# A change to a kernel

A Trainium2 kernel in Tile for eight cores. Each change is traced through the code before it is run; then its result is given, and at the end why.

## The inputs

From the reference program:

~~~python
kernel_name = 'mk_decoder_postln_d1_seqx_r4_5496be'
~~~

The reference program's inputs, by name, type and shape, before any split over the cores:

~~~text
x: bfloat16 [8, 112, 512]
ctx_1024: bfloat16 [8, 375, 256]
L0_attn_wq: bfloat16 [512, 512]
L0_attn_wk: bfloat16 [512, 512]
L0_attn_wv: bfloat16 [512, 512]
L0_attn_wo: bfloat16 [512, 512]
L0_xattn_Wq: bfloat16 [512, 2048]
L0_xattn_Wk: bfloat16 [256, 2048]
L0_xattn_Wv: bfloat16 [256, 2048]
L0_xattn_Wo: bfloat16 [2048, 512]
L0_xattn_gq: bfloat16 [128]
L0_xattn_gk: bfloat16 [128]
L0_ffn_gate_w: bfloat16 [8, 512]
L0_ffn_gate_bias: bfloat16 [8]
L0_ffn_shared_gw: bfloat16 [1408, 512]
L0_ffn_shared_dw: bfloat16 [512, 704]
L0_ffn_up_w: bfloat16 [8, 704, 512]
L0_ffn_down_w: bfloat16 [8, 512, 352]
~~~

## The kernel

This version passes the check below.

~~~python
from contextlib import ExitStack
import concourse.bass as bass
import concourse.tile as tile
from concourse import mybir
from concourse.replica_groups import get_cc_xor_peer_info, get_hbm_peer
F32 = mybir.dt.float32
BF = mybir.dt.bfloat16
U32 = mybir.dt.uint32
ALU = mybir.AluOpType
ACTF = mybir.ActivationFunctionType
AX = mybir.AxisListType
ENG = mybir.EngineType
T = 112
D = 512
H = 16
HD = 32
XD = 128
KV = 375
CD = 256
E_ = 8
EH = 4
HID = 352
HS = 704
KT = [(0, 128), (128, 128), (256, 119)]
NEG = -1.0e30
VG = (0, 1, 2)
NG = (0,)
MESH = ("core_a", "core_b", "hbm")
class Plan:
    LAG = {"PE": 0.2, "ACT": 0.13, "DVE": 0.13, "POOL": 0.2, "DMA": 0.0}
    def __init__(self, caps):
        self.caps, self.steps, self.writers, self.users = caps, [], {}, {}
        self.late = 0.0
    def loaded(self, token, t):
        self.step({"DMA": t}, None, w=(token,))
    def step(self, eng, fn, r=(), w=(), take=(), use=(), spare=0):
        i = len(self.steps)
        deps = {d for tok in r for d in self.writers[tok]}
        for tok in w:
            self.writers.setdefault(tok, []).append(i)
        for b in (*take, *use):
            self.users.setdefault(b, set()).add(i)
        self.steps.append((eng, fn, deps, take, (*take, *use), spare, self.late))
    def emit(self, order, idle_fn):
        engines = {"P": "PE", "A": "ACT", "D": "DVE", "V": "POOL"}
        words = order.split()
        todo = {i for i, (eng, *_) in enumerate(self.steps) if "DMA" not in eng}
        assert sorted(int(w[1:]) for w in words if w != "-") == sorted(todo)
        for w in words:
            if w == "-":
                idle_fn()
            else:
                self.steps[int(w[1:])][1](engines[w[0]])
ORDER = """
P17 P61 D18 P19 P23 P21 D20 D24 D22 P76 P80 D77 P92 A81 P68 A78 D93 P96 A69 D82 P72 D94 A97 P25 A70 D73 D98 A74 P84
D26 P71 P88 A85 P75 P27 D86 A89 D90 P79 P83 P87 A28 P91 P95 P99 P292 P29 A100 D293 P30 P34 P32 D31 P38 D35 A40 D33 P36
P101 D39 A43 P41 D102 D37 V103 A46 P44 D42 - D45 P52 - V104 P53 A49 P47 P119 D48 P111 D120 V106 P50 A112 P107 D121 A51
P54 P152 D108 V105 A113 P55 D109 A153 P127 D56 P123 A128 D58 P135 A124 P57 P115 D129 A125 D136 P59 P146 D60 P110 D116
P114 A147 P62 D137 D117 P162 D63 P154 A163 P131 A64 D155 P150 A132 D65 P118 P122 A151 P160 D133 P66 A161 P126 P158 D67
P165 A159 P257 A166 A167 P168 P130 D259 P134 P138 A169 P172 P170 A139 P195 D173 D171 A258 P140 A196 D174 P260 P178
D141 A197 P156 D179 V144 A261 P198 P200 D157 A175 P180 P264 P262 D181 A199 P271 V145 P148 A176 D265 P207 A149 D182
P202 D263 V143 A184 D177 P226 A183 D266 V142 D203 A267 D185 P269 A227 - - D272 - A268 P186 P229 D270 - A187 - P190
D201 A230 P188 - D273 A228 D191 P209 - D189 P164 A274 D210 P233 P192 A275 D204 D208 P238 A205 D234 P231 P240 A193 D232
P277 P279 A206 D276 P281 D211 D235 P194 D278 A236 D280 D282 A213 D241 P283 A212 D239 P285 D284 A237 P215 D242 D214
D286 P219 A244 P222 P217 D220 A243 P287 D216 D218 P288 A223 D245 P246 D289 P248 A247 P250 D249 P221 A251 D290 P253
D224 P252 A254 P225 D255 P256 P291
"""
def input_shard_spec():
    return {
        "x": (MESH, None, None),
        "ctx_1024": (MESH, None, None),
        "L0_ffn_up_w": ("hbm", None, None),
        "L0_ffn_down_w": ("hbm", None, None),
    }
def kernel(tc, ins, outs):
    nc = tc.nc
    ins = {k: v[tuple(slice(None) for _ in v.shape)] for k, v in ins.items()}
    outs = [o[tuple(slice(None) for _ in o.shape)] for o in outs]
    x_d = ins["x"][0]
    ctx_d = ins["ctx_1024"][0]
    out_d = outs[0]
    with (
        tc.sbuf_pool(name="const", bufs=1) as cp,
        tc.sbuf_pool(name="wts", bufs=1) as wp,
        tc.sbuf_pool(name="act", bufs=1) as ap,
        tc.sbuf_pool(name="work", bufs=2) as kp,
        tc.psum_pool(name="ps", bufs=1) as pp,
        tc.manual_schedule(engines={ENG.PE, ENG.Activation, ENG.DVE, ENG.SP}),
        ExitStack() as stack,
    ):
        def bank(tag, bufs):
            def alloc(shape, dt=F32):
                return pp.tile(shape, dt, tag=tag, bufs=bufs, name="ps_" + tag)
            return alloc
        sc = mm = ac = py = bank("ps", 8)
        mmul = nc.tensor.matmul
        dve, act = nc.vector, nc.scalar
        act.preload_act_table_set("natural_log_exp_and_others")
        load = nc.sync.dma_start
        x_sb = ap.tile([T, D], BF, name="x_sb", tag="x_sb")
        load(out=x_sb[:], in_=x_d)
        ctx_sb = ap.tile([128, 3, CD], BF, name="ctx_sb")
        load(out=ctx_sb[:, 0:2, :], in_=ctx_d[0:256, :].rearrange("(t p) c -> p t c", p=128))
        load(out=ctx_sb[0:119, 2, :], in_=ctx_d[256:375, :])
        w_attn = wp.tile([128, 4, 4, D], BF, name="w_attn", tag="w_attn")
        wT = {n: w_attn[:, i] for i, n in enumerate(("wq", "wk", "wv", "wo"))}
        Wk = wp.tile([128, 2, 2048], BF, name="Wk")
        Wv = wp.tile([128, 2, 2048], BF, name="Wv")
        Wq = wp.tile([128, 4, 2048], BF, name="Wq", tag="Wq")
        big = {"Wk": Wk, "Wv": Wv, "Wq": Wq}
        for n in ("Wk0", "wq", "wk", "wv", "Wq0", "Wk1", "Wv0", "wo", "Wv1", "Wq1", "Wo"):
            if n == "Wo":
                Wo = wp.tile([128, 16, D], BF, name="Wo", tag="w_attn")
                load(out=Wo[:], in_=ins["L0_xattn_Wo"].rearrange("(c p) n -> p c n", p=128))
            elif n in wT:
                load(out=wT[n], in_=ins["L0_attn_" + n], transpose=True)
            else:
                cols = slice(1024 * int(n[2]), 1024 * int(n[2]) + 1024)
                load(out=big[n[:2]][:, :, cols], in_=ins["L0_xattn_" + n[:2]][:, cols].rearrange("(c p) n -> p c n", p=128))
        gwT = wp.tile([128, 4, 2 * HS], BF, name="gwT")
        load(out=gwT[:], in_=ins["L0_ffn_shared_gw"], transpose=True)
        dwT = wp.tile([128, 6, D], BF, name="dwT")
        dw = ins["L0_ffn_shared_dw"]
        load(out=dwT[:, 0:5, :], in_=dw[:, 0:640], transpose=True)
        load(out=dwT[:, 5:6, :], in_=dw[:, 576:704], transpose=True)
        upT = []
        dnT = wp.tile([128, 3, EH * D], BF, name="dnT")
        dsrc = ins["L0_ffn_down_w"].rearrange("e c h -> (e c) h")
        for i in range(2):
            u = wp.tile([128, 4, 2 * HS], BF, name=f"upT{i}", tag="Wq" if i else "upT0")
            load(out=u[:], in_=ins["L0_ffn_up_w"][2 * i:2 * i + 2].rearrange("e h c -> (e h) c"), transpose=True)
            upT += [u[:, :, 0:HS], u[:, :, HS:2 * HS]]
            if i == 0:
                load(out=dnT[:, 0:2, :], in_=dsrc[:, 0:256], transpose=True)
                load(out=dnT[:, 2:3, :], in_=dsrc[:, 224:352], transpose=True)
        warm = cp.tile([128, 512], BF, name="warm")
        dve.memset(warm[:], 0.0)
        ident = cp.tile([128, 128], BF, name="ident")
        dve.memset(ident[:], 0.0)
        nc.gpsimd.affine_select(
            out=ident[:], in_=ident[:], compare_op=ALU.not_equal, fill=1.0, base=0,
            pattern=[[-1, 128]], channel_multiplier=1,
        )
        mq = cp.tile([T, 4, T], BF, name="mq")
        dve.memset(mq[:], 0.0)
        nc.gpsimd.affine_select(
            out=mq[:], in_=mq[:], compare_op=ALU.is_ge, fill=NEG, base=32,
            pattern=[[0, 4], [-1, T]], channel_multiplier=1,
        )
        eps = cp.tile([128, 2], F32, name="eps")
        dve.memset(eps[:, 0:1], 1e-5)
        dve.memset(eps[:, 1:2], 128e-5)
        ones = cp.tile([128, 128], BF, name="ones")
        dve.memset(ones[:], 1.0)
        nm1 = ap.tile([T, H], F32, name="nm1")
        rk = ap.tile([128, 2, 3, 2, 128], BF, name="rk")
        dve.memset(rk[:], 0.0)
        v1 = ap.tile([T, H, HD + 1], BF, name="v1", tag="v1")
        nc.gpsimd.memset(v1[:, :, HD:HD + 1], 1.0)
        gq = cp.tile([128, 1], BF, name="gq")
        gk = cp.tile([128, 1], BF, name="gk")
        nc.gpsimd.dma_start(out=gq[:], in_=ins["L0_xattn_gq"].unsqueeze(1))
        nc.gpsimd.dma_start(out=gk[:], in_=ins["L0_xattn_gk"].unsqueeze(1))
        gate_sb = cp.tile([E_, D], BF, name="gate_sb")
        nc.gpsimd.dma_start(out=gate_sb[:], in_=ins["L0_ffn_gate_w"])
        gbias = cp.tile([T, E_], BF, name="gbias")
        nc.gpsimd.dma_start(out=gbias[:], in_=ins["L0_ffn_gate_bias"].partition_broadcast(T))
        iota8 = cp.tile([T, E_], F32, name="iota8")
        nc.gpsimd.iota(iota8[:], pattern=[[1, E_]], base=0, channel_multiplier=0,
                       allow_small_or_imprecise_dtypes=True)
        g2 = cp.tile([128, 1], F32, name="g2")
        nc.gpsimd.tensor_tensor(out=g2[:], in0=gq[:], in1=gk[:], op=ALU.mult)
        libw = cp.tile([128, 8], BF, name="libw")
        nc.gpsimd.partition_broadcast(libw[:], warm[0:1, 0:8])
        my_e = (dve.partition_id() & 1) * EH
        def keep_warm(p, n):
            for _ in range(n):
                mmul(p[:], warm[:, 0:128], warm[:], start=True, stop=True, skip_group_check=True)
        keep_warm(mm([128, 512]), 8)
        def transposes(p, src, rows, chunks):
            for c in chunks:
                nc.tensor.transpose(p[:, c, :], src[0:rows, c * 128:(c + 1) * 128], ident[0:rows, 0:rows])
        def ln_stats(r):
            st = kp.tile([T, 6], F32, name="st")
            mv = kp.tile([T, 2], F32, name="mv")
            dve.bn_stats(out=st[:], in_=r[:])
            dve.bn_aggr(out=mv[:], in_=st[:])
            return mv
        def ln_rstd(mv):
            rstd = kp.tile([T, 1], F32, name="rstd")
            act.activation(out=rstd[:], in_=mv[:, 1:2], func=ACTF.Ln, bias=eps[0:T, 0:1])
            act.activation(out=rstd[:], in_=rstd[:], func=ACTF.Exp, scale=-0.5)
            return rstd
        def ln_out(o, r, mv, rstd):
            dve.tensor_scalar(out=o, in0=r[:], scalar1=mv[:, 0:1], scalar2=rstd[:], op0=ALU.subtract, op1=ALU.mult)
        def ln_centred(o, r, mv):
            c = ap.tile([T, D], BF, name="centred", tag="v1")
            dve.tensor_scalar(out=c[:], in0=r[:], scalar1=mv[:, 0:1], scalar2=None, op0=ALU.subtract)
            rstd = ln_rstd(mv)
            dve.tensor_scalar(out=o[:], in0=c[:], scalar1=rstd[:], scalar2=None, op0=ALU.mult)
        plan = Plan({"ps": 7, "sq": 6, "sn": 6, "Pn": 3, "PT": 2, "PC": 2, "sqq": 2, "lr": 2})
        for token, at in (
            ("ident", 3.0), ("mq", 3.4), ("gate", 10.0), ("x", 2.9), ("ctx", 3.4), ("wq", 5.4), ("wk", 7.5), ("wv", 9.6),
            ("Wk0", 11.3), ("Wk1", 12.9), ("wo", 14.7), ("Wv0", 16.3), ("Wv1", 17.9), ("Wq0", 21.1), ("Wq1", 24.3), ("Wo", 30.7), ("g2", 8.0),
        ):
            plan.loaded(token, at)
        t_ = {}
        def ps(key):
            return ("ps", key)
        def pe(us, fn, **k):
            plan.step({"PE": us}, lambda e: fn(), **k)
        def on_dve(us, fn, **k):
            plan.step({"DVE": us}, lambda e: fn(), **k)
        def on_act(us, fn, **k):
            plan.step({"ACT": us}, lambda e: fn(), **k)
        def copy(a_us, d_us, out, in_, **k):
            plan.step({"ACT": a_us, "DVE": d_us},
                      lambda e: (act.copy if e == "ACT" else dve.tensor_copy)(out=out(), in_=in_()), **k)
        def new(key, shape, dt=F32):
            t_[key] = mm(shape, dt)
            return t_[key]
        def tile_(name, shape, dt=BF):
            return ap.tile(shape, dt, name=name, tag=name)
        xT = tile_("xT", [128, 4, T])
        pe(0.25, lambda: transposes(new("xT", [128, 4, T], BF), x_sb, T, range(4)), r=("x", "ident"), w=("xT_p",), take=(ps("xT"),))
        on_dve(0.3, lambda: dve.tensor_copy(out=xT[:], in_=t_["xT"][:]), r=("xT_p",), w=("xT",), use=(ps("xT"),))
        ctxT = tile_("ctxT", [128, 2, 384])
        def ctx_T(t, k0, n):
            p = new(f"ctxT{t}", [128, 2, 128], BF)
            for c in range(2):
                nc.tensor.transpose(p[:, c, 0:n], ctx_sb[0:n, t, c * 128:(c + 1) * 128], ident[0:n, 0:n])
        for t, (k0, n) in enumerate(KT):
            pe(0.12, lambda t=t, k0=k0, n=n: ctx_T(t, k0, n), r=("ctx", "ident"), w=(f"ctxT_p{t}",), take=(ps(f"ctxT{t}"),))
            on_dve(0.2, lambda t=t, k0=k0, n=n: dve.tensor_copy(out=ctxT[:, :, k0:k0 + n], in_=t_[f"ctxT{t}"][:, :, 0:n]),
                   r=(f"ctxT_p{t}",), w=("ctxT",), use=(ps(f"ctxT{t}"),))
        qT = tile_("qT", [128, 4, T])
        kT = tile_("kT", [128, 4, T])
        def proj(key, w):
            p = new(key, [128, 4, T])
            for m in range(4):
                for c in range(4):
                    mmul(p[:, m, :], w[:, c, m * 128:(m + 1) * 128], xT[:, c, :], start=(c == 0), stop=(c == 3))
        pe(0.85, lambda: proj("q", wT["wq"]), r=("xT", "wq"), w=("q_p",), take=(ps("q"),))
        on_dve(0.53, lambda: dve.tensor_scalar(out=qT[:], in0=t_["q"][:], scalar1=HD ** -0.5, scalar2=None, op0=ALU.mult),
               r=("q_p",), w=("qT",), use=(ps("q"),))
        pe(0.85, lambda: proj("k", wT["wk"]), r=("xT", "wk"), w=("k_p",), take=(ps("k"),))
        copy(0.42, 0.53, lambda: kT[:], lambda: t_["k"][:], r=("k_p",), w=("kT",), use=(ps("k"),))
        def heads1(key, l, r_, cs, is_):
            for c in cs:
                for i in is_:
                    r = slice(32 * i, 32 * i + 32)
                    mmul(t_[f"{key}{i}"][:, c, :], l[r, c, :], r_[r, c, :], start=(c == 0), stop=False, skip_group_check=True)
        def all_heads():
            for i in range(4):
                new(f"S{i}", [T, 4, T])
            heads1("S", qT, kT, range(4), range(4))
        def shut_q(i):
            mmul(t_[f"S{i}"][:, :, 33:T], ident[0:T, 0:T], mq[:, :, 33:T], start=False, stop=True, skip_group_check=True)
        pe(0.3, all_heads, r=("qT", "kT"), w=("S",), take=tuple(ps(f"S{i}") for i in range(4)))
        for i in range(4):
            pe(0.2, lambda i=i: shut_q(i), r=("S", "mq"), w=(f"Sm{i}",), use=(ps(f"S{i}"),))
            on_dve(0.53, lambda i=i: dve.tensor_reduce(out=nm1[:, 4 * i:4 * i + 4], in_=t_[f"S{i}"][:], axis=AX.X, op=ALU.max, negate=True),
                   r=(f"Sm{i}",), w=(f"nm1{i}",), use=(ps(f"S{i}"),))
        def v_proj():
            p = new("v", [T, D])
            for c in range(4):
                mmul(p[:], xT[:, c, :], wT["wv"][:, c, :], start=(c == 0), stop=(c == 3))
        pe(1.05, v_proj, r=("xT", "wv"), w=("v_p",), take=(ps("v"),))
        copy(0.48, 0.6, lambda: v1[:, :, 0:HD], lambda: t_["v"][:].rearrange("p (h d) -> p h d", h=H), r=("v_p",), w=("v1",), use=(ps("v"),))
        P1 = tile_("P1", [T, 4, 4, T])
        P1T = tile_("P1T", [T, 4, 4, T])
        def numer1(i):
            for c in range(4):
                act.activation(out=P1[:, i, c, :], in_=t_[f"S{i}"][:, c, :], func=ACTF.Exp, bias=nm1[:, 4 * i + c:4 * i + c + 1])
        def p1_T(i):
            p = new(f"PT1{i}", [T, 4, T], BF)
            for c in range(4):
                nc.tensor.transpose(p[:, c, :], P1[:, i, c, :], ident[0:T, 0:T])
        for i in range(4):
            on_act(1.1, lambda i=i: numer1(i), r=(f"nm1{i}",), w=(f"P1n{i}",), use=(ps(f"S{i}"),))
            pe(0.24, lambda i=i: p1_T(i), r=(f"P1n{i}", "ident"), w=(f"P1p{i}",), take=(ps(f"PT1{i}"),))
            copy(0.42, 0.3, lambda i=i: P1T[:, i], lambda i=i: t_[f"PT1{i}"][:], r=(f"P1p{i}",), w=(f"P1{i}",), use=(ps(f"PT1{i}"),))
        o1 = tile_("o1", [T, D])
        o1v = o1[:].rearrange("p (h d) -> p h d", h=H)
        o1T = tile_("o1T", [128, 4, T])
        pv_seen = set()
        def pv1(i):
            if not pv_seen:
                new("po0", [T, 8, HD + 1])
                new("po1", [T, 8, HD + 1])
            for c in range(4):
                h = 4 * c + i
                mmul(t_[f"po{c // 2}"][:, h % 8, :], P1T[:, i, c, :], v1[:, h, :], start=(not pv_seen and c % 2 == 0), stop=(len(pv_seen) == 3),
                     skip_group_check=True)
            pv_seen.add(i)
        for i in range(4):
            po = (ps("po0"), ps("po1"))
            pe(0.2, lambda i=i: pv1(i), r=(f"P1{i}", "v1") + ((f"PV{i - 1}",) if i else ()), w=(f"PV{i}", "PV"),
               **({"use": po} if i else {"take": po}))
        def o1_half(half):
            rs = kp.tile([T, 8, 1], F32, name="rs")
            p = t_[f"po{half}"]
            dve.reciprocal(out=rs[:], in_=p[:, :, HD:HD + 1])
            dve.tensor_tensor(out=o1v[:, 8 * half:8 * half + 8, :], in0=p[:, :, 0:HD],
                              in1=rs[:].to_broadcast([T, 8, HD]), op=ALU.mult)
        for half in range(2):
            on_dve(0.58, lambda half=half: o1_half(half), r=("PV",), w=(f"o1{half}",), use=(ps(f"po{half}"),))
            pe(0.12, lambda half=half: transposes(t_["o1T"] if half else new("o1T", [128, 4, T], BF), o1, T, (2 * half, 2 * half + 1)),
               r=(f"o1{half}",) + (("o1T_p",) if half else ()), w=("o1T_p",), **({"use": (ps("o1T"),)} if half else {"take": (ps("o1T"),)}))
        on_dve(0.3, lambda: dve.tensor_copy(out=o1T[:], in_=t_["o1T"][:]), r=("o1T_p",), w=("o1T",), use=(ps("o1T"),))
        pe(0.28, lambda: mmul(new("y1", [T, D])[:], ident[0:T, 0:T], x_sb[:], start=True, stop=False), r=("x", "ident"), w=("y1i",), take=(ps("y1"),), spare=5)
        def wo1():
            for c in range(4):
                mmul(t_["y1"][:], o1T[:, c, :], wT["wo"][:, c, :], start=False, stop=(c == 3))
        pe(1.05, wo1, r=("o1T", "wo", "y1i"), w=("y1",), use=(ps("y1"),))
        x1b = tile_("x1b", [T, D])
        x1T = tile_("x1T", [128, 4, T])
        on_dve(0.85, lambda: t_.update(mv1=ln_stats(t_["y1"])), r=("y1",), w=("mv1",), use=(ps("y1"),))
        on_act(0.45, lambda: t_.update(rstd1=ln_rstd(t_["mv1"])), r=("mv1",), w=("rstd1",))
        on_dve(0.72, lambda: ln_out(x1b[:], t_["y1"], t_["mv1"], t_["rstd1"]), r=("rstd1", "mv1"), w=("x1b",), use=(ps("y1"),))
        pe(0.25, lambda: transposes(new("x1T", [128, 4, T], BF), x1b, T, range(4)), r=("x1b",), w=("x1T_p",), take=(ps("x1T"),))
        on_dve(0.3, lambda: dve.tensor_copy(out=x1T[:], in_=t_["x1T"][:]), r=("x1T_p",), w=("x1T",), use=(ps("x1T"),))
        k2 = ap.tile([128, H, 384], BF, name="k2", tag="k2")
        rb = [tile_(f"rb{i}", [128, 2, KV]) for i in range(8)]
        def k_proj(h):
            p = new(f"K{h}", [128, KV])
            for c in range(2):
                mmul(p[:], Wk[:, c, h * 128:(h + 1) * 128], ctxT[:, c, 0:KV], start=(c == 0), stop=(c == 1))
        def k_sq(e, h):
            t_[f"sq{h}"] = kp.tile([128, KV], BF, name="sq", bufs=6)
            if e == "DVE":
                dve.tensor_tensor(out=t_[f"sq{h}"][:], in0=k2[:, h, 0:KV], in1=k2[:, h, 0:KV], op=ALU.mult)
            else:
                act.activation(out=t_[f"sq{h}"][:], in_=k2[:, h, 0:KV], func=ACTF.Square)
        def k_ss(h):
            hf, j = divmod(h, 8)
            if f"ss{hf}" not in t_:
                new(f"ss{hf}", [128, 3, 8])
            for t, (k0, n) in enumerate(KT):
                mmul(t_[f"ss{hf}"][0:n, t, j:j + 1], t_[f"sq{h}"][:, k0:k0 + n], ones[:, 0:1], start=True, stop=True, skip_group_check=True)
        def k_rsq(hf):
            lr = kp.tile([128, 3, 8], F32, name="lr")
            for t0, t1, n in ((0, 2, 128), (2, 3, 119)):
                act.activation(out=lr[0:n, t0:t1], in_=t_[f"ss{hf}"][0:n, t0:t1], func=ACTF.Ln, scale=1.0 / XD, bias=eps[0:n, 0:1])
                act.activation(
                    out=rk[0:n, hf, t0:t1].rearrange("p t s (i z) -> p t s i z", i=4)[:, :, :, :, 0:1],
                    in_=lr[0:n, t0:t1].rearrange("p t (i s z) -> p t s i z", s=2, z=1), func=ACTF.Exp, scale=-0.5)
        def k_rT(hf):
            p = new(f"rk{hf}", [128, 2, 384], BF)
            for s in range(2):
                for t, (k0, n) in enumerate(KT):
                    nc.tensor.transpose(p[:, s, k0:k0 + n], rk[0:n, hf, t, s, :], ident[0:n, 0:n])
        rkT = [tile_(f"rkT{hf}", [128, 2, 384]) for hf in range(2)]
        for hf in range(2):
            plan.late = 4.0 * hf
            for h in range(8 * hf, 8 * hf + 8):
                pe(0.4, lambda h=h, hf=hf: k_proj(h), r=("ctxT", f"Wk{hf}"), w=(f"K_p{h}",), take=(ps(f"K{h}"),), spare=2)
                copy(0.36, 0.46, lambda h=h: k2[:, h, 0:KV], lambda h=h: t_[f"K{h}"][:], r=(f"K_p{h}",), w=(f"K{h}",), use=(ps(f"K{h}"),))
                plan.step({"DVE": 0.27, "ACT": 0.5}, lambda e, h=h: k_sq(e, h), r=(f"K{h}",), w=(f"sq{h}",), take=(("sq", h),))
                pe(0.1, lambda h=h: k_ss(h), r=(f"sq{h}",) + ((f"ss{hf}",) if h % 8 else ()), w=(f"ss{hf}",),
                   **({"use": (ps(f"ss{hf}"), ("sq", h))} if h % 8 else {"take": (ps(f"ss{hf}"),), "use": (("sq", h),)}))
            on_act(0.85, lambda hf=hf: k_rsq(hf), r=(f"ss{hf}",), w=(f"rk{hf}",), use=(ps(f"ss{hf}"),))
            pe(0.4, lambda hf=hf: k_rT(hf), r=(f"rk{hf}", "ident"), w=(f"rkT_p{hf}",), take=(ps(f"rk{hf}"),))
            on_dve(0.46, lambda hf=hf: dve.tensor_copy(out=rkT[hf][:, :, 0:KV], in_=t_[f"rk{hf}"][:, :, 0:KV]),
                   r=(f"rkT_p{hf}",), w=(f"rkT{hf}",), use=(ps(f"rk{hf}"),))
            for i in range(4):
                plan.step({"POOL": 1.12}, lambda e, hf=hf, i=i: nc.gpsimd.partition_broadcast(rb[4 * hf + i][:], rkT[hf][32 * i:32 * i + 1, :, 0:KV]),
                          r=(f"rkT{hf}",), w=(f"rb{4 * hf + i}",))
        V = {m: ap.tile([128, 3, 512], BF, name=f"V{m}") for m in VG}
        def v2_proj(m, t):
            k0, n = KT[t]
            p = new(f"V{m}{t}", [128, 512])
            for c in range(2):
                mmul(p[0:n, :], ctxT[:, c, k0:k0 + n], Wv[:, c, 512 * m:512 * m + 512], start=(c == 0), stop=(c == 1))
        for m in VG:
            plan.late = 4.0 * m
            for t, (k0, n) in enumerate(KT):
                pe(0.53, lambda m=m, t=t: v2_proj(m, t), r=("ctxT", f"Wv{m // 2}"), w=(f"V_p{m}{t}",), take=(ps(f"V{m}{t}"),), spare=2)
                copy(0.48, 0.6, lambda m=m, t=t, n=n: V[m][0:n, t, :], lambda m=m, t=t, n=n: t_[f"V{m}{t}"][0:n, :],
                     r=(f"V_p{m}{t}",), w=(f"V{m}",), use=(ps(f"V{m}{t}"),))
        plan.late = 0.0
        def q_proj(g):
            p = new(f"Q{g}", [128, 4, T])
            for j in range(4):
                h = 4 * g + j
                for c in range(4):
                    mmul(p[:, j, :], Wq[:, c, h * 128:(h + 1) * 128], x1T[:, c, :], start=(c == 0), stop=(c == 3))
        def q_sq(g):
            t_[f"sqq{g}"] = kp.tile([128, 4, T], BF, name="sqq")
            act.activation(out=t_[f"sqq{g}"][:], in_=t_[f"Q{g}"][:], func=ACTF.Square)
        def q_gain(e, g):
            t_[f"q2{g}"] = kp.tile([128, 4, T], BF, name="q2", bufs=4)
            if e == "DVE":
                dve.tensor_scalar(out=t_[f"q2{g}"][:], in0=t_[f"Q{g}"][:], scalar1=g2[:], scalar2=None, op0=ALU.mult)
            else:
                act.activation(out=t_[f"q2{g}"][:], in_=t_[f"Q{g}"][:], func=ACTF.Copy, scale=g2[:])
        def q_ss(g):
            p = new(f"qs{g}", [T, 4])
            for j in range(4):
                mmul(p[:, j:j + 1], t_[f"sqq{g}"][:, j, :], ones[:, 0:1], start=True, stop=True, skip_group_check=True)
        def q_rsq(g):
            r = t_[f"rq{g}"] = kp.tile([T, 4], F32, name="rq", bufs=4)
            act.activation(out=r[:], in_=t_[f"qs{g}"][:], func=ACTF.Ln, bias=eps[0:T, 1:2])
            act.activation(out=r[:], in_=r[:], func=ACTF.Exp, scale=-0.5)
        def score(g, j):
            mmul(new(f"X{g}{j}", [T, KV])[:], t_[f"q2{g}"][:, j, :], k2[:, 4 * g + j, 0:KV], start=True, stop=True)
        def score_max(g, j):
            if f"smax{g}" not in t_:
                t_[f"smax{g}"] = kp.tile([T, 4], F32, name="smax", bufs=4)
                t_[f"ssum{g}"] = kp.tile([T, 4], F32, name="ssum", bufs=4)
            t_[f"sn{g}{j}"] = kp.tile([T, KV], F32, name="sn", bufs=6)
            dve.tensor_tensor_reduce(out=t_[f"sn{g}{j}"][:], in0=t_[f"X{g}{j}"][:], in1=rb[2 * g + j // 2][0:T, j % 2, :],
                                     scale=t_[f"rq{g}"][:, j:j + 1], scalar=-3.0e38, op0=ALU.mult, op1=ALU.max,
                                     accum_out=t_[f"smax{g}"][:, j:j + 1])
        def neg(g, jj):
            m = t_[f"smax{g}"][:, 2 * jj:2 * jj + 2]
            dve.tensor_scalar(out=m, in0=m, scalar1=-1.0, scalar2=None, op0=ALU.mult)
        def numer(g, j):
            if f"Pn{g}" not in t_:
                t_[f"Pn{g}"] = kp.tile([T, 4, KV], BF, name="Pn", bufs=3)
            act.activation(out=t_[f"Pn{g}"][:, j, :], in_=t_[f"sn{g}{j}"][:], func=ACTF.Exp, bias=t_[f"smax{g}"][:, j:j + 1],
                           accum_out=t_[f"ssum{g}"][:, j:j + 1])
        def norm(g, jj):
            sl = slice(2 * jj, 2 * jj + 2)
            ssum, P = t_[f"ssum{g}"], t_[f"Pn{g}"]
            dve.reciprocal(out=ssum[:, sl], in_=ssum[:, sl])
            for j in (2 * jj, 2 * jj + 1):
                dve.tensor_scalar(out=P[:, j, :], in0=P[:, j, :], scalar1=ssum[:, j:j + 1], scalar2=None, op0=ALU.mult)
        def inv_sum(g):
            inv = t_[f"inv{g}"] = kp.tile([T, 4], BF, name="inv", bufs=4)
            with nc.allow_low_precision("bf16 weights"):
                dve.reciprocal(out=inv[:], in_=t_[f"ssum{g}"][:])
        def spread(g):
            t_[f"R{g}s"] = kp.tile([128, 4, T], BF, name="Rs")
            p = new(f"R{g}", [128, 4, T])
            for j in range(4):
                mmul(p[:, j, :], t_[f"inv{g}"][:, j:j + 1].to_broadcast([T, 128]), ident[0:T, 0:T], start=(j == 0), stop=(j == 3))
        def p_T(g, t):
            k0, n = KT[t]
            if f"PT{g}" not in t_:
                t_[f"PT{g}"] = kp.tile([128, 3, 4, T], BF, name="PT")
            p = new(f"PTp{g}{t}", [128, 4, T], BF)
            for j in range(4):
                nc.tensor.transpose(p[0:n, j, :], t_[f"Pn{g}"][:, j, k0:k0 + n], ident[0:T, 0:T])
        def o_heads(g):
            p = new(f"O{g}", [128, 4, T])
            for j in range(4):
                for t, (k0, n) in enumerate(KT):
                    mmul(p[:, j, :], V[g][0:n, t, j * 128:(j + 1) * 128], t_[f"PT{g}"][0:n, t, j, :], start=(t == 0), stop=(t == 2))
        def p_ctx(g, cc):
            if f"PC{g}" not in t_:
                t_[f"PC{g}"] = kp.tile([128, 2, 4, T], BF, name="PC")
            p = new(f"PCp{g}{cc}", [128, 4, T])
            for t, (k0, n) in enumerate(KT):
                mmul(p[:], ctx_sb[0:n, t, cc * 128:(cc + 1) * 128], t_[f"PT{g}"][0:n, t], start=(t == 0), stop=(t == 2))
        def o_proj(g):
            p = new(f"O{g}", [128, 4, T])
            for j in range(4):
                h = 4 * g + j
                for cc in range(2):
                    mmul(p[:, j, :], Wv[:, cc, h * 128:(h + 1) * 128], t_[f"PC{g}"][:, cc, j, :], start=(cc == 0), stop=(cc == 1))
        def y_init():
            p = new("y2", [T, D])
            mmul(p[:], ident[0:T, 0:T], x1b[:], start=True, stop=False)
        pe(0.27, y_init, r=("x1b",), w=("y2",), take=(ps("y2"),))
        y_done = []
        def y_add(g):
            y_done.append(g)
            for j in range(4):
                mmul(t_["y2"][:], o2T[g][:, j, :], Wo[:, 4 * g + j, :], start=False, stop=(len(y_done) == 4 and j == 3))
        o2T = [tile_(f"o2T{g}", [128, 4, T]) for g in range(4)]
        for g in range(4):
            plan.late = 4.0 * g
            pe(0.92, lambda g=g: q_proj(g), r=("x1T", f"Wq{g // 2}"), w=(f"Q{g}",), take=(ps(f"Q{g}"),), spare=1)
            on_act(0.42, lambda g=g: q_sq(g), r=(f"Q{g}",), w=(f"sqq{g}",), take=(("sqq", g),), use=(ps(f"Q{g}"),))
            plan.step({"DVE": 0.59, "ACT": 0.52}, lambda e, g=g: q_gain(e, g), r=(f"Q{g}", "g2"), w=(f"q2{g}",), use=(ps(f"Q{g}"),))
            pe(0.15, lambda g=g: q_ss(g), r=(f"sqq{g}",), w=(f"qs{g}",), take=(ps(f"qs{g}"),), use=(("sqq", g),))
            on_act(0.42, lambda g=g: q_rsq(g), r=(f"qs{g}",), w=(f"rq{g}",), use=(ps(f"qs{g}"),))
            for jj in range(2):
                js = (2 * jj, 2 * jj + 1)
                for j in js:
                    pe(0.2, lambda g=g, j=j: score(g, j), r=(f"q2{g}", f"K{4 * g + j}"), w=(f"X{g}{j}",), take=(ps(f"X{g}{j}"),), spare=1)
                    on_dve(0.53, lambda g=g, j=j: score_max(g, j), r=(f"X{g}{j}", f"rq{g}", f"rb{2 * g + jj}"), w=(f"sn{g}{j}", f"sm{g}{jj}"),
                           take=(("sn", (g, j)),), use=(ps(f"X{g}{j}"),))
                on_dve(0.08, lambda g=g, jj=jj: neg(g, jj), r=(f"sm{g}{jj}",), w=(f"nm{g}{jj}",))
                for j in js:
                    first = {"take": (("Pn", g),)} if j == 0 else {}
                    on_act(0.6, lambda g=g, j=j: numer(g, j), r=(f"nm{g}{jj}", f"sn{g}{j}") + ((f"n{g}0",) if j else ()), w=(f"n{g}{jj}",),
                           use=(("sn", (g, j)),) + ((("Pn", g),) if j else ()), **first)
                if g in NG:
                    on_dve(0.66, lambda g=g, jj=jj: norm(g, jj), r=(f"n{g}{jj}",), w=(f"P{g}{jj}",), use=(("Pn", g),))
            if g not in NG:
                on_dve(0.08, lambda g=g: inv_sum(g), r=(f"n{g}0", f"n{g}1"), w=(f"dg{g}",))
            for t, (k0, n) in enumerate(KT):
                first = {"take": (ps(f"PTp{g}{t}"), ("PT", g)), "use": (("Pn", g),)} if t == 0 else {"take": (ps(f"PTp{g}{t}"),), "use": (("Pn", g), ("PT", g))}
                pe(0.24, lambda g=g, t=t: p_T(g, t), r=((f"P{g}0", f"P{g}1") if g in NG else (f"n{g}0", f"n{g}1")) + ((f"PTp{g}0",) if t else ()), w=(f"PTp{g}{t}",), **first)
                copy(0.42, 0.3, lambda g=g, t=t, n=n: t_[f"PT{g}"][0:n, t], lambda g=g, t=t, n=n: t_[f"PTp{g}{t}"][0:n],
                     r=(f"PTp{g}{t}",), w=(f"PT{g}",), use=(ps(f"PTp{g}{t}"), ("PT", g)))
            if g in VG:
                pe(0.69, lambda g=g: o_heads(g), r=(f"PT{g}", f"V{g}"), w=(f"O{g}",), take=(ps(f"O{g}"),), use=(("PT", g),))
            else:
                for cc in range(2):
                    first = {"take": (ps(f"PCp{g}{cc}"), ("PC", g)), "use": (("PT", g),)} if cc == 0 else {"take": (ps(f"PCp{g}{cc}"),), "use": (("PT", g), ("PC", g))}
                    pe(0.69, lambda g=g, cc=cc: p_ctx(g, cc), r=(f"PT{g}", "ctx") + ((f"PCp{g}0",) if cc else ()), w=(f"PCp{g}{cc}",), **first)
                    copy(0.42, 0.53, lambda g=g, cc=cc: t_[f"PC{g}"][:, cc], lambda g=g, cc=cc: t_[f"PCp{g}{cc}"][:],
                         r=(f"PCp{g}{cc}",), w=(f"PC{g}",), use=(ps(f"PCp{g}{cc}"), ("PC", g)))
                pe(0.46, lambda g=g: o_proj(g), r=(f"PC{g}", f"Wv{g // 2}"), w=(f"O{g}",), take=(ps(f"O{g}"),), use=(("PC", g),))
            if g in NG:
                copy(0.42, 0.53, lambda g=g: o2T[g][:], lambda g=g: t_[f"O{g}"][:], r=(f"O{g}",), w=(f"o2T{g}",), use=(ps(f"O{g}"),))
            else:
                pe(0.23, lambda g=g: spread(g), r=(f"dg{g}", f"PTp{g}0"), w=(f"R{g}",), take=(ps(f"R{g}"),))
                copy(0.42, 0.53, lambda g=g: t_[f"R{g}s"][:], lambda g=g: t_[f"R{g}"][:], r=(f"R{g}",), w=(f"R{g}s",), use=(ps(f"R{g}"),))
                on_dve(0.53, lambda g=g: dve.tensor_tensor(out=o2T[g][:], in0=t_[f"O{g}"][:], in1=t_[f"R{g}s"][:], op=ALU.mult),
                       r=(f"O{g}", f"R{g}s"), w=(f"o2T{g}",), use=(ps(f"O{g}"),))
            pe(1.05, lambda g=g: y_add(g), r=(f"o2T{g}", "Wo", "y2"), w=("y2",), use=(ps("y2"),))
        plan.late = 0.0
        gateT = cp.tile([128, 4, E_], BF, name="gateT")
        def gate_T():
            p = new("gate", [128, 4, E_], BF)
            for c in range(4):
                nc.tensor.transpose(p[:, c, :], gate_sb[:, c * 128:(c + 1) * 128], ident[0:E_, 0:E_])
        pe(0.2, gate_T, r=("gate", "ident"), w=("gate_p",), take=(ps("gate"),), spare=4)
        on_dve(0.08, lambda: dve.tensor_copy(out=gateT[:], in_=t_["gate"][:]), r=("gate_p",), use=(ps("gate"),))
        idle_ps = mm([128, 512])
        def idle():
            mmul(idle_ps[:, 0:256], warm[:, 0:128], warm[:, 0:256], start=True, stop=True, skip_group_check=True)
        plan.emit(ORDER, idle)
        py2 = t_["y2"]
        mv2 = ln_stats(py2)
        keep_warm(mm([128, 512]), 8)
        x2b = ap.tile([T, D], BF, name="x2b", tag="o1")
        ln_centred(x2b, py2, mv2)
        act.preload_act_table_set("silu_and_others")
        x2T = ap.tile([128, 4, T], BF, name="x2T")
        for chunks, copy_to in ((range(0, 2), dve.tensor_copy), (range(2, 4), act.copy)):
            p = ac([128, 4, T], BF)
            transposes(p, x2b, T, chunks)
            sl = slice(chunks[0], chunks[-1] + 1)
            copy_to(out=x2T[:, sl, :], in_=p[:, sl, :])
        OTHER = {0: (1, 32), 1: (2, 64), 3: (2, 32)}
        HOME = {0: 256, 1: 288, 3: 256}
        AWAY = {0: 256, 1: 288, 3: 256}
        upC = wp.tile([128, 4, 2, 3, 128], BF, name="upC", tag="Wk")
        C = {0: 0, 1: 1, 3: 2}
        def up_part(copy_to, k, e, lo, hi, h0):
            copy_to(out=upC[:, :, :, C[k], lo:hi],
                    in_=upT[e].rearrange("p c (g h) -> p c g h", g=2)[:, :, :, h0:h0 + hi - lo])
        def pack_early():
            g = nc.gpsimd.tensor_copy
            up_part(g, 0, 0, 32, 128, HOME[0])
            up_part(g, 0, 1, 0, 32, AWAY[0])
            up_part(g, 1, 1, 64, 128, HOME[1])
            for k in (0, 1, 3):
                e, n = OTHER[k]
                g(out=dnT[0:n, 2, k * D:(k + 1) * D], in_=dnT[AWAY[k] - 224:AWAY[k] - 224 + n, 2, e * D:(e + 1) * D])
        def pack_late():
            up_part(dve.tensor_copy, 1, 2, 0, 64, AWAY[1])
            up_part(dve.tensor_copy, 3, 2, 0, 32, AWAY[3])
            up_part(dve.tensor_copy, 3, 3, 32, 128, HOME[3])
        x2Tn = ap.tile([128, 4, T], BF, name="x2Tn")
        got = ap.tile([T, D], BF, name="got", tag="P1")
        every = ap.tile([T, 7, D], BF, name="every", tag="k2")
        nc.gpsimd.memset(every[:], 0.0)
        pack_early()
        exchange = tc.collective(replica_groups=[list(range(8))], shared_outs=[x2Tn[:], got[:], every[:]], sems=4)
        cc = stack.enter_context(exchange)
        def swap(dst, src, recv):
            for arm in tc.SwitchCoreId([ENG.Pool]):
                to = get_hbm_peer(arm.pa)
                cc.remote_dma(dst, src, remote_sem=recv, pid=to.peer_pid,
                              routing_id=to.peer_routing_id, dma_engine_mask=to.peer_dma_mask)
            cc.wait_inc(recv, to.peer_dma_mask.bit_count(), acquire=[dst])
        swap(x2Tn[:], x2T[:], cc.sems[0])
        def router(xt, name, dt):
            plg = ac([T, E_])
            for c in range(4):
                mmul(plg[:], xt[:, c, :], gateT[:, c, :], start=(c == 0), stop=(c == 3))
            sig = kp.tile([T, E_], F32, name="sig")
            act.activation(out=sig[:], in_=plg[:], func=ACTF.Tanh, scale=0.5)
            bia = kp.tile([T, E_], F32, name="bia")
            m8 = kp.tile([T, 8], F32, name="m8")
            i8 = kp.tile([T, 8], U32, name="i8")
            f8 = kp.tile([T, 8], F32, name="f8")
            we = kp.tile([T, E_], F32, name="we")
            w0 = kp.tile([T, E_], F32, name="w0")
            den = kp.tile([T, 1], F32, name="den")
            mine = ap.tile([T, EH], dt, name=name)
            def rank():
                dve.tensor_scalar(out=sig[:], in0=sig[:], scalar1=0.5, scalar2=0.5, op0=ALU.mult, op1=ALU.add)
                dve.tensor_tensor(out=bia[:], in0=sig[:], in1=gbias[:], op=ALU.add)
                dve.max(out=m8[:], in_=bia[:])
            def pick():
                dve.max_index(out=i8[:], in_max=m8[:], in_values=bia[:])
                dve.tensor_copy(out=f8[:], in_=i8[:])
                dve.scalar_tensor_tensor(out=w0[:], in0=iota8[:], scalar=f8[:, 0:1], in1=sig[:], op0=ALU.is_equal, op1=ALU.mult)
                dve.scalar_tensor_tensor(out=we[:], in0=iota8[:], scalar=f8[:, 1:2], in1=sig[:], op0=ALU.is_equal, op1=ALU.mult)
            def scale():
                dve.tensor_tensor(out=we[:], in0=we[:], in1=w0[:], op=ALU.add)
                dve.tensor_reduce(out=den[:], in_=we[:], axis=AX.X, op=ALU.add)
                dve.reciprocal(out=den[:], in_=den[:])
                dve.tensor_scalar(out=mine[:], in0=we[:, bass.ds(my_e, EH)], scalar1=den[:], scalar2=None, op0=ALU.mult)
            return mine, (rank, pick, scale)
        def glu(xt, gate, up):
            pgt = sc([128, 3, T])
            put = mm([128, 3, T])
            for pt, ws in ((pgt, gate), (put, up)):
                for k, w in enumerate(ws):
                    for c in range(4):
                        mmul(pt[:, k, :], w(c), xt[:, c, :], start=(c == 0), stop=(c == 3))
            return pgt, put, len(gate)
        def gated(products):
            n = products[2]
            sg = kp.tile([128, 3, T], BF, name="sg")
            act.activation(out=sg[:, 0:n], in_=products[0][:, 0:n], func=ACTF.Silu)
            return sg
        def hidden(products, wt=None, sg=None):
            _, put, n = products
            sg = sg or gated(products)
            if wt is not None:
                dve.tensor_tensor(out=sg[:, 0:n], in0=sg[:, 0:n], in1=wt, op=ALU.mult)
            h = kp.tile([128, 3, T], BF, name="hT", bufs=3)
            dve.tensor_tensor(out=h[:, 0:n], in0=put[:, 0:n], in1=sg[:, 0:n], op=ALU.mult)
            return h
        hc = [0, 128, 256, 384, 512, 576]
        hk = [128, 128, 128, 128, 64, 128]
        def glu_s(half):
            ks = hc[3 * half:3 * half + 3]
            cols = lambda k0: (lambda c: gwT[:, c, k0:k0 + 128])
            return hidden(glu(x2T, [cols(HS + k) for k in ks], [cols(k) for k in ks]))
        def down_s(pd, half, h):
            for k in range(3):
                i = 3 * half + k
                mmul(pd[:], h[0:hk[i], k, :], dwT[0:hk[i], i, :], start=(i == 0), stop=False)
        size = {0: 3, 1: 3, 2: 2, 3: 3}
        def glu_e(e, xt):
            cols = lambda k0: (lambda c: upT[e][:, c, k0:k0 + 128])
            mixed = lambda g: (lambda c: upC[:, c, g, C[e]])
            ws = [[cols(g * HID), cols(g * HID + 128)] + ([mixed(g)] if e in C else []) for g in range(2)]
            return glu(xt, *ws)
        def down_e(pd, e, h, first, last):
            for k in range(size[e]):
                mmul(pd[:], h[:, k, :], dnT[:, k, e * D:(e + 1) * D], start=(first and k == 0), stop=(last and k == size[e] - 1))
        def spread_weights(w, name, tag, pool):
            pw = sc([128, EH, T])
            for i in range(EH):
                mmul(pw[:, i, :], w[:, i:i + 1].to_broadcast([T, 128]), ident[0:T, 0:T], start=(i == 0), stop=(i == EH - 1))
            wc = pool.tile([128, 11, T], BF, name=name, tag=tag)
            out, k = {}, 0
            for e in ORDER_E:
                out[e] = wc[:, k:k + size[e], :]
                act.copy(out=out[e], in_=pw[:, e:e + 1, :].to_broadcast([128, size[e], T]))
                if e in OTHER:
                    o, n = OTHER[e]
                    act.copy(out=wc[0:n, k + 2, :], in_=pw[0:n, o, :])
                k += size[e]
            return out
        accn = ap.tile([T, D], BF, name="accn", tag="x1")
        ORDER_E = (0, 1, 3, 2)
        h0 = glu_s(0)
        h1 = glu_s(1)
        we, steps = router(x2T, "we", BF)
        for f in steps:
            f()
        acc = py([T, D])
        down_s(acc, 0, h0)
        products = glu_e(0, x2T)
        sg = gated(products)
        down_s(acc, 1, h1)
        wc = spread_weights(we, "wc", "Wv", wp)
        h = hidden(products, wc[0], sg)
        wen, steps = router(x2Tn, "wen", BF)
        for f in steps:
            f()
        accn_ps = py([T, D])
        res = ap.tile([T, D], BF, name="res")
        own, e, wcn = True, 0, None
        for nxt in [(False, i) for i in ORDER_E] + [(True, i) for i in ORDER_E[1:]] + [None]:
            if nxt == (True, ORDER_E[-1]):
                dve.tensor_tensor(out=res[:], in0=x2b[:], in1=got[:], op=ALU.add)
            if nxt is None:
                mmul(acc[:], ident[0:T, 0:T], res[:], start=False, stop=False)
            else:
                products = glu_e(nxt[1], x2T if nxt[0] else x2Tn)
                sg = gated(products)
            last = e == ORDER_E[-1]
            if wcn is None:
                down_e(acc, e, h, False, False)
                wcn = spread_weights(wen, "wcn", "rk", ap)
                pack_late()
            else:
                down_e(acc if own else accn_ps, e, h, not own and e == 0, last)
            if nxt:
                hn = hidden(products, (wc if nxt[0] else wcn)[nxt[1]], sg)
            if not own and last:
                dve.tensor_copy(out=accn[:], in_=accn_ps[:])
                swap(got[:], accn[:], cc.sems[1])
            if nxt:
                h, (own, e) = hn, nxt
        act.preload_act_table_set("natural_log_exp_and_others")
        y = ap.tile([T, D], BF, name="y", tag="x_sb")
        mv3 = ln_stats(acc)
        ln_centred(y, acc, mv3)
        load(out=out_d[0], in_=y[:])
        parts = ((1, 4), (4, 8))
        for arm in tc.SwitchCoreId([ENG.Pool]):
            rank = arm.logical % 8
            for i, (lo, hi) in enumerate(parts):
                recv = cc.sems[2 + i]
                if lo <= rank < hi:
                    to = get_cc_xor_peer_info(arm.logical, rank, node_id_4=arm.node_id_4)
                    cc.remote_dma(every[:, rank - 1], y[:], remote_sem=recv, pid=to.peer_pid,
                                  routing_id=to.peer_routing_id, dma_engine_mask=to.peer_dma_mask)
                elif rank == 0:
                    inc = 0
                    for r in range(lo, hi):
                        back = get_cc_xor_peer_info(arm.logical + r, r, node_id_4=arm.node_id_4)
                        inc += back.peer_dma_mask.bit_count()
                    cc.wait_inc(recv, inc, acquire=[every[:, lo - 1:hi - 1]])
        for lo, hi in parts:
            load(out=out_d[lo:hi].rearrange("r p f -> p r f"), in_=every[:, lo - 1:hi - 1])
~~~

## The check

Each version is built for the chip and then run in the instruction-level simulator with its race detector on. The run must end, and the outputs must be finite and agree with the reference within bounds. A version can fail by a data race, a semaphore race, a deadlock, NaN or inf, wrong values, a read of memory that it has not written, or a refusal by the build. The simulator fills memory that was never written with NaN and refuses most reads of bytes that still belong to an earlier tile. Tile gives a tile its slot at its first write; tiles of one tag take their slots in the order in which the code first writes them, while other ready work may be reordered; a deadlock over slots is found when the kernel is built. The race detector takes semaphore waits and drains, with what follows from them, as order. Queue order serves between TensorE's matmuls and transposes, except in the row-tile case below; on another engine it does not order a compute instruction's write after an earlier compute instruction's read, whatever the distance. It also counts as data races, when nothing orders them, two engines on one PSUM bank and 32-partition quadrant, reads included; two matmuls from different row tiles of one tiling mode into one bank and quadrant; and two Pool instructions in which different Q7 cores both read or both write the same 16 partitions, the cores being counted from each operand's start partition. A wait on an engine's compute instruction covers its earlier compute instructions. Most reads of SBUF or PSUM bytes last written under another tensor's name are refused, padding included.

## Change 1, to the kernel above

~~~diff
--- before.py
+++ after.py
@@ -546,7 +546,7 @@
             copy_to(out=upC[:, :, :, C[k], lo:hi],
                     in_=upT[e].rearrange("p c (g h) -> p c g h", g=2)[:, :, :, h0:h0 + hi - lo])
         def pack_early():
-            g = nc.gpsimd.tensor_copy
+            g = dve.tensor_copy
             up_part(g, 0, 0, 32, 128, HOME[0])
             up_part(g, 0, 1, 0, 32, AWAY[0])
             up_part(g, 1, 1, 64, 128, HOME[1])
@@ -561,7 +561,6 @@
         got = ap.tile([T, D], BF, name="got", tag="P1")
         every = ap.tile([T, 7, D], BF, name="every", tag="k2")
         nc.gpsimd.memset(every[:], 0.0)
-        pack_early()
         exchange = tc.collective(replica_groups=[list(range(8))], shared_outs=[x2Tn[:], got[:], every[:]], sems=4)
         cc = stack.enter_context(exchange)
         def swap(dst, src, recv):
@@ -644,16 +643,13 @@
             pw = sc([128, EH, T])
             for i in range(EH):
                 mmul(pw[:, i, :], w[:, i:i + 1].to_broadcast([T, 128]), ident[0:T, 0:T], start=(i == 0), stop=(i == EH - 1))
-            wc = pool.tile([128, 11, T], BF, name=name, tag=tag)
-            out, k = {}, 0
+            wc = pool.tile([128, EH, 3, T], BF, name=name, tag=tag)
             for e in ORDER_E:
-                out[e] = wc[:, k:k + size[e], :]
-                act.copy(out=out[e], in_=pw[:, e:e + 1, :].to_broadcast([128, size[e], T]))
+                act.copy(out=wc[:, e, 0:size[e]], in_=pw[:, e:e + 1, :].to_broadcast([128, size[e], T]))
                 if e in OTHER:
                     o, n = OTHER[e]
-                    act.copy(out=wc[0:n, k + 2, :], in_=pw[0:n, o, :])
-                k += size[e]
-            return out
+                    act.copy(out=wc[0:n, e, 2], in_=pw[0:n, o])
+                yield wc[:, e, 0:size[e]]
         accn = ap.tile([T, D], BF, name="accn", tag="x1")
         ORDER_E = (0, 1, 3, 2)
         h0 = glu_s(0)
@@ -666,31 +662,38 @@
         products = glu_e(0, x2T)
         sg = gated(products)
         down_s(acc, 1, h1)
-        wc = spread_weights(we, "wc", "Wv", wp)
+        spread = spread_weights(we, "wc", "Wv", wp)
+        wc = {0: next(spread)}
         h = hidden(products, wc[0], sg)
         wen, steps = router(x2Tn, "wen", BF)
+        accn_ps = py([T, D])
+        res = ap.tile([T, D], BF, name="res")
+        n0 = glu_e(0, x2Tn)
+        s0 = gated(n0)
         for f in steps:
             f()
-        accn_ps = py([T, D])
-        res = ap.tile([T, D], BF, name="res")
-        own, e, wcn = True, 0, None
-        for nxt in [(False, i) for i in ORDER_E] + [(True, i) for i in ORDER_E[1:]] + [None]:
+        down_e(acc, 0, h, False, False)
+        for e in ORDER_E[1:]:
+            wc[e] = next(spread)
+        n1 = glu_e(ORDER_E[1], x2Tn)
+        s1 = gated(n1)
+        pack_late()
+        spread = spread_weights(wen, "wcn", "rk", ap)
+        h = hidden(n0, next(spread), s0)
+        own, e = False, 0
+        for nxt in [(False, i) for i in ORDER_E[1:]] + [(True, i) for i in ORDER_E[1:]] + [None]:
             if nxt == (True, ORDER_E[-1]):
                 dve.tensor_tensor(out=res[:], in0=x2b[:], in1=got[:], op=ALU.add)
             if nxt is None:
                 mmul(acc[:], ident[0:T, 0:T], res[:], start=False, stop=False)
+            elif nxt == (False, ORDER_E[1]):
+                hn = hidden(n1, next(spread), s1)
             else:
                 products = glu_e(nxt[1], x2T if nxt[0] else x2Tn)
                 sg = gated(products)
+                hn = hidden(products, wc[nxt[1]] if nxt[0] else next(spread), sg)
             last = e == ORDER_E[-1]
-            if wcn is None:
-                down_e(acc, e, h, False, False)
-                wcn = spread_weights(wen, "wcn", "rk", ap)
-                pack_late()
-            else:
-                down_e(acc if own else accn_ps, e, h, not own and e == 0, last)
-            if nxt:
-                hn = hidden(products, (wc if nxt[0] else wcn)[nxt[1]], sg)
+            down_e(acc if own else accn_ps, e, h, not own and e == 0, last)
             if not own and last:
                 dve.tensor_copy(out=accn[:], in_=accn_ps[:])
                 swap(got[:], accn[:], cc.sems[1])
~~~

### Trace

1. The diff, hunk by hunk.
   - Hunk 1: inside `pack_early`, `g` changes from `nc.gpsimd.tensor_copy` to `dve.tensor_copy`. It touches `upC` (tag "Wk") and `dnT`.
   - Hunk 2: the call `pack_early()` after `nc.gpsimd.memset(every[:], 0.0)` goes.
   - Hunk 3: `spread_weights` becomes a generator. `wc` changes from `[128, 11, T]` to `[128, EH, 3, T]`, under tags "Wv" and "rk", and the PSUM tile `pw` is read over several `next` calls.
   - Hunk 4: `wc` is drawn lazily, `n0`/`s0` and `n1`/`s1` are computed before the loop, and `pack_late()` moves to after `n1 = glu_e(ORDER_E[1], x2Tn)`. The loop starts at `ORDER_E[1:]`, `down_e` comes after `hidden`, and `spread` is rebound.

2. `spread` was also the name of the function used by `lambda g=g: spread(g)`. Does the rebinding break those lambdas? They run inside `plan.emit(ORDER, idle)`, which returns long before `spread = spread_weights(we, "wc", "Wv", wp)`. The name still holds the function then.

3. New shape of `wc`. Per partition it takes 4 x 3 x 112 x 2 = 2688 bytes. Under "Wv" the slot is 2 x 2048 x 2 = 8192 bytes; under "rk" it is 2 x 3 x 2 x 128 x 2 = 3072 bytes. Both fit. Each `yield wc[:, e, 0:size[e]]` follows the copies that fill it: for e=0, three chunks from `pw[:, 0:1, :]`, then rows 0:32 of chunk 2 from `pw[0:32, 1]`. For e=2, two chunks and no patch. The yielded shape `[128, size, T]` matches `sg[:, 0:n]`. No unwritten chunk is read.

4. Generator order. The first `next` makes e=0; the loop `for e in ORDER_E[1:]` draws 1, 3, 2. For the second generator the draws are e=0 (`h = hidden(n0, next(spread), s0)`), then 1 for `n1`, then 3 and 2 for `(False, 3)` and `(False, 2)`. That makes four draws and four yields, each for the matching expert.

5. Loop trips. Trip 1: `own, e = False, 0`, `nxt = (False, 1)`; `down_e(accn_ps, 0, h, True, False)` opens `accn_ps` with start. Middle trip: e=2 is last with own False, so the copy to `accn` and the swap run, and `nxt = (True, 1)` was already computed. Last trip: `nxt` None, e=2 own, the residual matmul goes in, and `down_e(acc, 2, h, False, True)` stops. The own e=0 term moved to `down_e(acc, 0, h, False, False)`. The accumulation is complete.

6. PSUM tag "ps", 8 slots. Around the second `spread_weights`: `acc`, `n0` (2), `n1` (2) and the new `pw` are 6, with the old `pw` freed by the draw of e=2; `accn_ps` makes 7 at its first write. Before `glu_e(3, x2Tn)` asks for two more, `n0` and `n1` have been consumed by `hidden`. No slot cycle appears. For `sg` (2 slots), the tiles are the own one, `s0` and `s1`; the own one is last read by `h = hidden(products, wc[0], sg)`, which precedes `s0`.

7. Now the packing. Where does `pack_early` run after hunk 2? Hunk 2 shifts line numbers by -1 (561,7 to 561,6), hunk 3 begins at 644 to 643, the same shift, so nothing is inserted between. Hunk 3 goes 16 to 13, shift -4, and hunk 4 begins 666 to 662, so nothing is inserted there either. In hunk 4 the added calls include `pack_late()`, `glu_e`, `gated`, `hidden`, `down_e` and `next`; `pack_early()` is not among the added calls. The rest of the file has no other call. The function is defined and never invoked, so changing its engine has no effect.

8. Which bytes did it write? `up_part(g, 0, 0, 32, 128, HOME[0])` and `up_part(g, 0, 1, 0, 32, AWAY[0])` fill `upC[:, :, :, 0, 0:128]`. `up_part(g, 1, 1, 64, 128, HOME[1])` fills `upC[:, :, :, 1, 64:128]`. `pack_late` fills only index 1 columns 0:64 and index 2 columns 0:128. So index 0 entirely, and half of index 1, have no writer in this version.

9. Who reads them? `products = glu_e(0, x2T)`: `e in C` holds with `C[0] = 0`, so `mixed(g)` passes `upC[:, c, g, 0]` as the stationary operand, for c in 0..3 and both g. This comes before any write to `upC` at all, since `pack_late()` stands later. `upC` has tag "Wk", so its place is the slot of `Wk`, whose 8192 bytes hold the cross-attention weights written under that other name. Either the bytes are never written for `upC` or they still carry `Wk`'s data. Is there a memset of `upC`? None is printed. The read fails.

10. Second place: `n1 = glu_e(ORDER_E[1], x2Tn)` is `glu_e(1, ...)`, reading `upC[:, c, g, 1]` for all 128 columns. It now comes before `pack_late()`, which writes columns 0:64. In the old order `pack_late()` ran on the first trip and `glu_e(1, x2Tn)` on the second. So this read also precedes its writer, and Tile would make the later copy wait for the matmul rather than the reverse.

11. Third place: `dnT[0:n, 2, ...]` was patched by `pack_early` with the other expert's rows. Without it, those rows keep the transposed load of `dsrc[:, 224:352]`, which is written memory with rows 224 and up. That alone would give wrong sums, but `down_e` comes after the matmuls of step 9.

12. Could the read of step 9 surface otherwise? `upC` has its first write in `pack_late`, after the first reader in program order. A builder that gives slots at the first write might complain about the unplaced tile during the build, or see a cycle; the printed lines do not settle how such a read is reported. The cause in every case is a read of a tile whose bytes nothing wrote. NaN would only follow if the read were let through.

13. Weighing: step 9 is certain on every schedule and is met first, at the first routed expert; step 10 is certain but later; step 11 is a value error that is not reached. The generator, the slots and the accumulation order close. The forecast is a refused read of unwritten `upC` bytes, or bytes still owned by `Wk`, with some doubt only about whether the build reports it in another form.

Verdict before the run: it reads memory that it has not written, or goes out of bounds (chance of passing: 2 in 100).

### Result

The version read memory that it had not written, or went out of bounds.

~~~text
concourse.bass_interp.WorkerFailure: Worker process crashed during simulation: 1 (exit code 1), 2 (exit code 1), 3 (exit code 1), 4 (exit code 1), 5 (exit code 1), 6 (exit code 1), 7 (exit code 1), 8 (exit code 1)
Worker 1 raised RuntimeError: Attempt to read data for sbuf tensor upC_1067 (id: 142) accessed memory that's potentially conflicting with
- Wk_118 (line 107, id: 9)
(The other workers' errors are in this exception's `raised`, and on stderr.)
~~~

## Trying a fix

Step 9 found this fault: the read of `upC_1067` meets bytes of `Wk_118`, since both carry tag "Wk" and `pack_early()` is never called. Steps 10 and 11 name its companions: `pack_late()` after `n1`, and the unpatched `dnT`. The repair calls the packer before `glu_e(0, x2T)` and moves `pack_late()` before `n1`.

~~~diff
--- before.py
+++ after.py
@@ -660,4 +660,5 @@
         acc = py([T, D])
         down_s(acc, 0, h0)
+        pack_early()
         products = glu_e(0, x2T)
         sg = gated(products)
@@ -676,7 +677,7 @@
         for e in ORDER_E[1:]:
             wc[e] = next(spread)
+        pack_late()
         n1 = glu_e(ORDER_E[1], x2Tn)
         s1 = gated(n1)
-        pack_late()
         spread = spread_weights(wen, "wcn", "rk", ap)
         h = hidden(n0, next(spread), s0)
~~~

Index 0 and columns 64:128 of index 1 are now written before the first mixed matmul, columns 0:64 and index 2 before `n1`. The `dnT` patches precede every `down_e`. DVE then waits only for loads, finished readers of "Wk" and its own earlier copies, so no cycle is expected. PSUM stays within 8 tiles and `sg` within 2. The remaining risk is a fault in the reordered loop that the refused read hid. Chance of passing: 86 in 100.

The patched version passed the check.

The run confirms that both packs, written ahead of their readers, pass the check; the patched version was not run on a chip. The patch cures the fault and keeps the packing on DVE. No run tested the `pack_late()` move or the `dnT` copies alone, so neither is proven. The printed code shows no further place to mend.

## Why change 1 failed

The deciding rule is the check's: most reads of bytes last written under another tensor's name are refused, this matmul's among them. With `bufs=1`, a shared tag gives a tile the room of an older one, and it takes a write under the new name to make those bytes its own.

In the earlier passing kernel `pack_early()` stood before the exchange, and `pack_late()` ran on the first trip, before `glu_e(1, x2Tn)`.

A chip would be harmed: by the code the matmul would take cross-attention weights as expert weights, giving wrong sums (not run).

The trace in hindsight. Step 9 decided it, resting on steps 7 and 8, which hold. The message settles step 12's doubt: the build let the read through and the simulator refused it.

Step 6 is false in "`accn_ps` makes 7 at its first write". In code order `hidden(n0, ...)` and `hidden(n1, ...)` come before that first `down_e`, so `acc`, the new `pw` and `accn_ps` are live: 3. Its 6 is too high as well: `s0` and `s1` have already read the two `pgt` tiles, so at the first write of the new `pw` only `acc`, the two `put` tiles and `pw` are live: 4.

Step 12's last two sentences mislead: nothing wrote these bytes as `upC`, but the slot was written as `Wk`, so a read let through would return those weights, not the NaN of memory never written.

Step 10's read of index 1 before `pack_late()` and step 11's unpatched `dnT` rows are real in the failing version, but its run stopped before showing either. The patched version has neither, since both packs now precede their readers.

To carry over. When a change moves a helper to another engine and deletes its call, search the whole new text for a remaining call, then list the bytes the helper wrote and the first reader of each, above all for a tile that takes over an older tile's tag.
